# Expert-weight split in the prelude: staging loads and scratch stores moved from half-expert to per-chunk granularity

A Trainium2 kernel in raw Bass, reviewed for correctness before it was run.

## The reference

~~~python
import numpy as np
import jax
import jax.numpy as jnp
def _softmax(x, axis=-1):
    return jax.nn.softmax(x, axis=axis)
def _gelu(x):
    return jax.nn.gelu(x, approximate=True)
def _silu(x):
    return jax.nn.silu(x)
def _sigmoid(x):
    return jax.nn.sigmoid(x)
def _layernorm(x, axis=-1, eps=1e-05):
    m = jnp.mean(x, axis=axis, keepdims=True)
    v = jnp.var(x, axis=axis, keepdims=True)
    return (x - m) / jnp.sqrt(v + eps)
def _scatter_add(tgt, idx, src, axis=0):
    return tgt.at[idx].add(src)
def _segment_sum(src, seg, n):
    return jax.ops.segment_sum(src, seg, n)
kernel_name = 'mk_adaln_ffn_d2_seqx_r4_fa6ca3'
def setup_inputs(seed: int=0):
    np.random.seed(seed)
    _w = jnp.asarray
    def _rec_inputs():
        import jax
        import jax.numpy as jnp
        _rk = jax.random.key(seed)
        x = -1.394e-06 + 0.9999 * jax.random.normal(jax.random.fold_in(_rk, 1), (4, 512, 512), jnp.float32)
        _lenS = 512 - jax.random.randint(jax.random.fold_in(_rk, 7), (4,), 0, max(1, 512 // 4) + 1, jnp.int32)
        _lenS2 = 512 - jax.random.randint(jax.random.fold_in(_rk, 8), (4,), 0, max(1, 512 // 4) + 1, jnp.int32)
        cond_2048 = -0.00499425 + 1.0058 * jax.random.normal(jax.random.fold_in(_rk, 11), (4, 512), jnp.float32)
        return (x, cond_2048)
    x, cond_2048 = _rec_inputs()
    def _L0_cond_setup():
        import jax, jax.numpy as jnp
        import numpy as np
        B, T, D = (16, 128, 512)
        key = jax.random.key(seed)
        k0, k1, k2, k3 = jax.random.split(key, 4)
        scale = 1.0 / np.sqrt(D)
        return {'initial_state': jax.random.normal(k0, (B, D), jnp.float32), 'inputs': jax.random.normal(k1, (B, T, D), jnp.float32), 'W_ih': jax.random.normal(k2, (D, 3 * D), jnp.float32) * scale, 'W_hh': jax.random.normal(k3, (D, 3 * D), jnp.float32) * scale, 'b_ih': jnp.zeros((3 * D,), jnp.float32), 'b_hh': jnp.zeros((3 * D,), jnp.float32)}
    _L0_cond_all = _L0_cond_setup()
    _L0_cond_in = {k: v for k, v in _L0_cond_all.items() if k in ('W_ih', 'W_hh', 'b_ih', 'b_hh')}
    del _L0_cond_all
    def _L0_ffn_setup():
        import jax, jax.numpy as jnp
        import numpy as np
        NUM_EXPERTS = 8
        RANK = 16
        TOP_K = 2
        SCALING = 32.0 / RANK
        IN_F = 512
        OUT_F = 512
        key = jax.random.key(seed)
        k1, k2, k3, k4, k5 = jax.random.split(key, 5)
        B, T = (4, 512)
        x = jax.random.normal(k1, (B, T, IN_F), dtype=jnp.float32)
        bound_w = 1.0 / np.sqrt(IN_F)
        weight = jax.random.uniform(k2, (OUT_F, IN_F), jnp.float32, -bound_w, bound_w)
        lora_A = jax.random.uniform(k3, (NUM_EXPERTS, RANK, IN_F), jnp.float32, -bound_w, bound_w)
        lora_B = 0.02 * jax.random.normal(k4, (NUM_EXPERTS, OUT_F, RANK), dtype=jnp.float32)
        router_w = jax.random.uniform(k5, (NUM_EXPERTS, IN_F), jnp.float32, -bound_w, bound_w)
        return {'x': x, 'weight': weight, 'lora_A': lora_A, 'lora_B': lora_B, 'router_w': router_w}
    _L0_ffn_all = _L0_ffn_setup()
    _L0_ffn_in = {k: v for k, v in _L0_ffn_all.items() if k in ('weight', 'lora_A', 'lora_B', 'router_w')}
    del _L0_ffn_all
    def _L1_cond_setup():
        import jax, jax.numpy as jnp
        import numpy as np
        N, C, L_IN, L_OUT = (32, 64, 512, 512)
        key = jax.random.key(seed)
        k1, k2 = jax.random.split(key)
        inp = jax.random.normal(k1, (N, C, L_IN), dtype=jnp.float32)
        grid = jax.random.uniform(k2, (N, L_OUT), dtype=jnp.float32) * 2.0 - 1.0
        return {'input': inp, 'grid': grid, 'padding_mode': 1, 'align_corners': 1}
    _L1_cond_all = _L1_cond_setup()
    _L1_cond_in = {k: v for k, v in _L1_cond_all.items() if k in ()}
    del _L1_cond_all
    def _L1_ffn_setup():
        import jax, jax.numpy as jnp
        import numpy as np
        NUM_EXPERTS = 8
        TOP_K = 2
        key = jax.random.key(seed)
        ks = jax.random.split(key, 7)
        B, S, H, I, E = (4, 512, 512, 512, NUM_EXPERTS)
        sc = 0.02
        return {'hidden_states': jax.random.normal(ks[0], (B, S, H), dtype=jnp.float32), 'gate_w': jax.random.normal(ks[1], (E, H), dtype=jnp.float32) * sc, 'gate_b': jax.random.normal(ks[2], (E,), dtype=jnp.float32) * sc, 'w1': jax.random.normal(ks[3], (E, 2 * I, H), dtype=jnp.float32) * sc, 'b1': jax.random.normal(ks[4], (E, 2 * I), dtype=jnp.float32) * sc, 'w2': jax.random.normal(ks[5], (E, H, I), dtype=jnp.float32) * sc, 'b2': jax.random.normal(ks[6], (E, H), dtype=jnp.float32) * sc}
    _L1_ffn_all = _L1_ffn_setup()
    _L1_ffn_in = {k: v for k, v in _L1_ffn_all.items() if k in ('gate_w', 'gate_b', 'w1', 'b1', 'w2', 'b2')}
    del _L1_ffn_all
    return {'x': x, 'cond_2048': cond_2048, 'L0_cond_W_ih': _L0_cond_in['W_ih'], 'L0_cond_W_hh': _L0_cond_in['W_hh'], 'L0_cond_b_ih': _L0_cond_in['b_ih'], 'L0_cond_b_hh': _L0_cond_in['b_hh'], 'L0_ffn_weight': _L0_ffn_in['weight'], 'L0_ffn_lora_A': _L0_ffn_in['lora_A'], 'L0_ffn_lora_B': _L0_ffn_in['lora_B'], 'L0_ffn_router_w': _L0_ffn_in['router_w'], 'L1_ffn_gate_w': _L1_ffn_in['gate_w'], 'L1_ffn_gate_b': _L1_ffn_in['gate_b'], 'L1_ffn_w1': _L1_ffn_in['w1'], 'L1_ffn_b1': _L1_ffn_in['b1'], 'L1_ffn_w2': _L1_ffn_in['w2'], 'L1_ffn_b2': _L1_ffn_in['b2']}
def reference(x, cond_2048, L0_cond_W_ih, L0_cond_W_hh, L0_cond_b_ih, L0_cond_b_hh, L0_ffn_weight, L0_ffn_lora_A, L0_ffn_lora_B, L0_ffn_router_w, L1_ffn_gate_w, L1_ffn_gate_b, L1_ffn_w1, L1_ffn_b1, L1_ffn_w2, L1_ffn_b2):
    import jax
    import jax.numpy as jnp
    def _L0_cond_ref(initial_state, inputs, W_ih, W_hh, b_ih, b_hh):
        import jax, jax.numpy as jnp
        import numpy as np
        B, T, D = (16, 128, 512)
        def cell(h, x):
            gi = x @ W_ih + b_ih
            gh = h @ W_hh + b_hh
            i_r, i_z, i_n = jnp.split(gi, 3, axis=-1)
            h_r, h_z, h_n = jnp.split(gh, 3, axis=-1)
            r = jax.nn.sigmoid(i_r + h_r)
            z = jax.nn.sigmoid(i_z + h_z)
            n = jnp.tanh(i_n + r * h_n)
            h_new = (1.0 - z) * n + z * h
            return (h_new, h_new)
        xs = jnp.swapaxes(inputs, 0, 1)
        _, hs = jax.lax.scan(cell, initial_state, xs)
        return jnp.swapaxes(hs, 0, 1)
    def _L0_ffn_ref(x, weight, lora_A, lora_B, router_w):
        import jax, jax.numpy as jnp
        import numpy as np
        NUM_EXPERTS = 8
        RANK = 16
        TOP_K = 2
        SCALING = 32.0 / RANK
        IN_F = 512
        OUT_F = 512
        B, T, D = x.shape
        N = B * T
        base = jnp.einsum('btd,od->bto', x, weight)
        logits = jnp.einsum('btd,ed->bte', x, router_w)
        probs = jax.nn.softmax(logits, axis=-1)
        topk_vals, topk_idx = jax.lax.top_k(probs, TOP_K)
        topk_vals = topk_vals / topk_vals.sum(axis=-1, keepdims=True)
        w_dense = jnp.zeros((N, NUM_EXPERTS), dtype=x.dtype).at[jnp.arange(N)[:, None], topk_idx.reshape(N, TOP_K)].set(topk_vals.reshape(N, TOP_K))
        x_flat = x.reshape(N, D)
        Ax = jnp.einsum('nd,erd->ner', x_flat, lora_A)
        expert_out = jnp.einsum('ner,ne,eor->no', Ax, w_dense, lora_B) * SCALING
        return base + expert_out.reshape(B, T, OUT_F)
    def _L1_cond_ref(input, grid, padding_mode, align_corners):
        import jax, jax.numpy as jnp
        import numpy as np
        N, C, L_IN, L_OUT = (32, 64, 512, 512)
        L = input.shape[2]
        if align_corners:
            ix = (grid + 1.0) * 0.5 * (L - 1)
        else:
            ix = ((grid + 1.0) * L - 1.0) * 0.5
        x0 = jnp.floor(ix)
        w1 = ix - x0
        w0 = 1.0 - w1
        i0 = x0.astype(jnp.int32)
        i1 = i0 + 1
        i0c = jnp.clip(i0, 0, L - 1)
        i1c = jnp.clip(i1, 0, L - 1)
        v0 = jnp.take_along_axis(input, i0c[:, None, :], axis=2)
        v1 = jnp.take_along_axis(input, i1c[:, None, :], axis=2)
        if padding_mode:
            return w0[:, None, :] * v0 + w1[:, None, :] * v1
        else:
            m0 = ((i0 >= 0) & (i0 < L)).astype(input.dtype)
            m1 = ((i1 >= 0) & (i1 < L)).astype(input.dtype)
            return (w0 * m0)[:, None, :] * v0 + (w1 * m1)[:, None, :] * v1
    def _L1_ffn_ref(hidden_states, gate_w, gate_b, w1, b1, w2, b2):
        import jax, jax.numpy as jnp
        import numpy as np
        NUM_EXPERTS = 8
        TOP_K = 2
        B, S, H = hidden_states.shape
        x = hidden_states.reshape(-1, H)
        logits = x @ gate_w.T + gate_b
        top_vals, top_idx = jax.lax.top_k(logits, TOP_K)
        routing = jax.nn.softmax(top_vals.astype(jnp.float32), axis=-1).astype(x.dtype)
        out = jnp.zeros_like(x)
        E = w1.shape[0]
        for e in range(E):
            h = x @ w1[e].T + b1[e]
            x_glu = h[:, 0::2]
            x_lin = h[:, 1::2]
            y = x_glu * jax.nn.sigmoid(1.702 * x_glu) * (x_lin + 1.0)
            ye = y @ w2[e].T + b2[e]
            we = jnp.sum(routing * (top_idx == e), axis=-1)
            out = out + ye * we[:, None]
        return out.reshape(B, S, H)
    x = x + _L0_ffn_ref(_L0_cond_ref(cond_2048, x, L0_cond_W_ih, L0_cond_W_hh, L0_cond_b_ih, L0_cond_b_hh), L0_ffn_weight, L0_ffn_lora_A, L0_ffn_lora_B, L0_ffn_router_w)
    x = x + _L1_ffn_ref(_L1_cond_ref(x, cond_2048, 1, 1), L1_ffn_gate_w, L1_ffn_gate_b, L1_ffn_w1, L1_ffn_b1, L1_ffn_w2, L1_ffn_b2)
    return x
_drawn_inputs = setup_inputs
def setup_inputs(seed=0):
    import zlib
    import numpy as np
    out = dict(_drawn_inputs(seed))
    spreads = {'L0_cond_b_ih': (0.0, 0.1), 'L0_cond_b_hh': (0.0, 0.305)}
    factors = {'L1_ffn_gate_b': 3.988, 'L1_ffn_b1': 8.0, 'L1_ffn_b2': 4.114}
    for name, (base, spread) in spreads.items():
        noise = np.random.default_rng([zlib.crc32(name.encode()), seed]).standard_normal(out[name].shape)
        drawn = base * np.exp(spread * noise) if base else spread * noise
        out[name] = jnp.asarray(drawn.astype(out[name].dtype))
    for name, factor in factors.items():
        out[name] = (out[name] * factor).astype(out[name].dtype)
    return out
~~~

## The kernel before

This version passed the check below.

Parts that the change does not touch are left out, as marked.

~~~python
import numpy as np
import concourse.bass as bass
from concourse import mybir
from contextlib import ExitStack
F32 = mybir.dt.float32
F16 = mybir.dt.float16
I32 = mybir.dt.int32
U32 = mybir.dt.uint32
AX = mybir.AxisListType.X
ACT = mybir.ActivationFunctionType
ALU = mybir.AluOpType
B, T, D = 4, 512, 512
P = 128
K = D // P
TB = 64
NB = T // TB
N = B * TB
G3 = 3 * K
E = 8
RANK = 16
HALF = (K * 2 * D + K * D) // 2
UPW = K * 2 * D
CHUNK = 384
PER = HALF // CHUNK
GIB = G3 * N
LORA_SCALE = 32.0 / RANK
AS, WS = 16.0, 64.0
PS = AS * WS
FT = P
FB = T // FT
FN = B * FT
NT = (2 * FN + E * (P - 1)) // P
SLOT = 6
HEAD = 30
EVEN, ODD = (NT + 1) // 2, NT // 2
assert NT == 15 and HEAD + NT * SLOT <= FT
VISITS = (0, 7, 6, 5, 1, 4, 3, 2)
KEPT = (0, 4, 7)
FIRST, LATER = 16, 21
PARTS = ((0, 0), (1, 0), (0, 1))
UP = [(half, k, w, a) for half in range(2) for k in range(K) for w, a in PARTS + ((None, None),) * (k == K - 1)]
DOWN = [(k, w, a) for k in range(K) for w, a in PARTS] + [(None, None, None)]
LOW = [(k, w, a) for k in range(K) for w, a in PARTS]
GI = [(k, w, a) for k in range(K) for w, a in PARTS]
BASE = [(o, k, w, a) for o in range(K) for k in range(K) for w, a in PARTS]
SAMPLE = [(b, k, w, a) for b in range(B) for k in range(K) for w, a in PARTS]
BASE_CUT = {2: (0, 8), 3: (8, 16), 4: (16, 24), 6: (24, 32), 7: (32, 40), 8: (40, 48)}
SAMPLE_CUT = {11: (0, 6), 12: (6, 14), 13: (14, 22), 14: (22, 30), 15: (30, 39), 16: (39, 48)}
UP_CUT = {-1: (0, 5), 0: (5, 12), 1: (12, 19), 2: (19, 26)}
DOWN_CUT = {3: (0, 5), 4: (5, 13)}
RW = P + E
GRID_CHAIN = 2 + 3 * K
X_LO = [s + q for s in (13, 2 + FIRST, 2 + 2 * FIRST, 2 + 3 * FIRST, TB + 2, TB + 2 + LATER) for q in range(2)]
# ... lines 54 to 65 left out
GRID_AT = grid_steps()
# ... lines 67 to 69 left out
GIS = {v: pieces(G3, len(GI), n) for v, n in [(1, FIRST - 2)] + [(v, FIRST if v < 5 else LATER) for v in range(2, NB)]}
# ... lines 71 to 80 left out
def adaln_ffn_kernel(nc, x, h0, grid, w_ih, w_hh, b_ih, b_hh, w_base, lora_a, lora_b, w_router,
                     w_gate, b_gate, w_moe, b1, b2, ident, sel_all, iota_e, iota_f, out):
    scratch = nc.dram_tensor("moe_split", (2 * E, P, 2, HALF), F16).ap()
    gates_in = nc.dram_tensor("gates_in", (NB, P, GIB), F32).ap()
    up_rows = nc.dram_tensor("up_rows", (2, 2 * K * E, P), F16).ap()
    down_rows = nc.dram_tensor("down_rows", (E, 2, D), F16).ap()
    x_rows = nc.dram_tensor("x_rows", (NT * P, 2 * D), F16).ap()
    y_rows = nc.dram_tensor("y_rows", (NT * P, D), F32).ap()
    ctx = ExitStack()
    with ctx:
        def sb(name, shape, dt):
            return ctx.enter_context(nc.sbuf_tensor(name, shape, dt))
        def pb(name):
            return ctx.enter_context(nc.psum_tensor(name, [P, 512], F32))
        def sem(name):
            return ctx.enter_context(nc.semaphore(name))
        whh = sb("whh", [P, 2, K, 3 * D], F16)
        wih = sb("wih", [P, 2, K, 3 * D], F16)
        wm = sb("wm", [P, 2, 2, 2, HALF], F16)
        wbase = sb("wbase", [P, 2, K, D], F16)
        wlr = sb("wlr", [P, 2, K, RW], F16)
# ... lines 102 to 104 left out
        gi = sb("gi", [P, 2, G3, B, TB], F32)
        hxs = sb("hxs", [P, 2, 2, K, B, FT], F16)
        xr = sb("xr", [P, K, B, FT], F32)
        x1 = sb("x1", [P, K, B, FT], F32)
        x1s = sb("x1s", [P, 2, K, B, FT], F16)
        brow = sb("brow", [P, 2, 3 * D], F16)
        bg = sb("bg", [P, E], F32)
# ... lines 112 to 165 left out
        stage_l0 = xr_f[:, K * N:2 * K * N]
        wm32 = [wm[:, i].rearrange("p a b n -> p (a b n)").bitcast(F32) for i in range(2)]
        g_t, g_d, g_a, g_r = (x1_f[:, i * D:(i + 1) * D] for i in range(4))
        g_in, spare = (x1s_f32[:, i * D:(i + 1) * D] for i in (1, 3))
# ... lines 170 to 183 left out
        axw = sig.rearrange("p (b e r) -> p b e r", b=B, e=E)
        axs = unit(4).rearrange("p (a n) -> p a n", a=2)
        got = [[xr_f[:, b * D:(b + 1) * D], x1s_f32[:, b * D:(b + 1) * D]] for b in range(B)]
        bank_g = [pb(f"bank_g{i}") for i in range(2)]
        bank = [pb(f"bank{i}") for i in range(4)]
        bank_l = [pb(f"bank_l{i}") for i in range(2)]
        half_l = [bk[:, :].bitcast(F16).rearrange("p (a k n) -> p a k n", a=2, k=K) for bk in bank_l]
        bank_glu, bank_lin, bank_down = bank[0:3]
        bank_xt = bank[3][:, :].bitcast(F16).rearrange("p (a k n) -> p a k n", a=2, k=K)
        bank_yt = half_l[0]
        p_low = [bk[:, 0:2 * RW].rearrange("p (b c) -> p b c", c=RW) for bk in bank_l]
        p_log = bank[0][:, 0:B * E].rearrange("p (b e) -> p b e", e=E)
        p_rank = bank[1][:, 0:B * E].rearrange("p (b e) -> p b e", e=E)
        p_count = bank[1][:, B * E:(B + 1) * E]
        h = hh[:, :, 1:2].rearrange("p (k b) o -> p k (b o)", b=B)
        hs_cols, early_cols = (v[:, :, :].rearrange("p c s -> p (c s)") for v in (hs, hs_early))
        hs_new = hs[:, 0:2 * K * B].rearrange("p (g o) s -> p s g o", o=2)[:, :, :, 1]
        hs_hi, hs_lo = hs_new[:, 0], hs_new[:, 1]
        early_scan = hs_early[:, 0:2 * K * B, 0]
        early_hi = hs_early[:, 0:2 * K * B].rearrange("p (g o) s -> p s g o", o=2)[:, 0, :, 1]
        ext = xt[:, :, 5:8 * B:8]
        rows = xt[:, :, :].rearrange("p m (c o) -> p m c o", o=2)[:, :, :, 0]
        terms = xt[:, :, 0:8 * B].rearrange("p m (b i) -> p m b i", i=8)[:, :, :, 4:7]
        pairs = {n: v[:, :, :].rearrange("p a o -> p (a o)") for n, v in
                 (("r", rz[:, 0:K * B]), ("seq_n", seq_n), ("na", na), ("omz", omz), ("seq_h", seq_h), ("hh", hh))}
        names = """
            const_in bias_in l0_in x_in grid_in block_in row_stored zeroed
            setup_dve zero_set warm wih_hi whh_hi b2_hi b1_mm b1_hi l0_hi wih_split whh_split row_split l0_split moe_lo moe_hi
            h_hi h_ready gates_mm now_in rz_pre n_pre rz_done n_done gru_chain h_kept
            x_hi x_split gi_mm gi_done grid_chain grid_r grid_hi
            low_mm top_diff top_prob route_chain axw_done axt_mm ax_hi ax_lo l0_mm x1_done x1_hi x1_lo
            sample_mm x2_hi x2_lo x2t_mm x2t_out gate_mm pick_done rank_mm slots_done eid_done scattered
            xt_mm xt_out up_mm sig_done lin_done y_done y_hi y_lo yt_mm yt_out down_mm d_out
            scaled combined back_mm final_done out_stored
        """.split()
        S = {n: sem(n) for n in names}
        stage_in = [sem("stage_in_a"), sem("stage_in_b")]
        stored = [sem("stored_a"), sem("stored_b")]
        gi_stored = [sem("gi_stored_a"), sem("gi_stored_b")]
        gi_in = [sem("gi_in_a"), sem("gi_in_b")]
        up_in = [sem("up_in_a"), sem("up_in_b")]
        down_in = [sem("down_in_a"), sem("down_in_b")]
        rows_in = [sem("rows_in_a"), sem("rows_in_b")]
        y_stored = [sem("y_stored_a"), sem("y_stored_b")]
        gathered = [sem(f"gathered_{b}") for b in range(B)]
        wih_in = [sem(f"wih_in_{gate}") for gate in "rzn"]
        whh_in = [sem(f"whh_in_{gate}") for gate in "rzn"]
        block = ctx.enter_context(nc.Block())
        GRU_CHAIN = 5
        def part_of(w, q):
            return w.rearrange("p (k n) -> p k n", k=K)[:, :, q * D:(q + 1) * D]
        def strips(w, q, k):
            by_strip = whh[:, w, k].rearrange("p (j g m c) -> p g m j c", j=K, g=3, c=32)
            return by_strip[:, q]
        def up_at(at):
            return slice(at % HALF, at % HALF + D)
        def uses(f, h, par):
            return f * (ODD if par else EVEN) + h
        @block.sync
        def _(sp):
            for q in range(3):
                sp.dma_start(part_of(wm32[0], q), part_of(w_ih, q)).then_inc(wih_in[q], 16)
                if q == 0:
                    sp.dma_start(xv, x[0]).then_inc(S["x_in"], 16)
                    for dst, src in ((bi[:, :], b_ih), (bh[:, :], b_hh), (h_in, h0.rearrange("p k b -> p (k b)")),
                                     (b1s[:, :, :, :], b1), (b2f, b2),
                                     (bg[:, :], b_gate.to_broadcast([P, E]))):
                        sp.dma_start(dst, src).then_inc(S["bias_in"], 16)
            for q in range(3):
                sp.dma_start(part_of(wm32[1], q), part_of(w_hh, q)).then_inc(whh_in[q], 16)
            for dst, src in ((idt[:, :], ident), (iote[:, :], iota_e), (iotf[:, :], iota_f)):
                sp.dma_start(dst, src).then_inc(S["const_in"], 16)
            def load_x(v):
                sp.wait_ge(S["x_split"], v)
                sp.dma_start(xv, x[VISITS[v]]).then_inc(S["x_in"], 16)
            def load_half(n):
                sp.dma_start(wm32[0][:, n % 2 * HALF:(n % 2 + 1) * HALF], w_moe[n]).then_inc(stage_in[n % 2], 16)
            def load_l0(q):
                if q:
                    sp.wait_ge(S["l0_split"], q)
                if q < 2:
                    sp.dma_start(stage_l0, w_base[:, q * 2 * D:(q + 1) * 2 * D]).then_inc(S["l0_in"], 16)
                if q == 2:
                    sp.dma_start(stage_l0[:, 0:D], lora_a).then_inc(S["l0_in"], 16)
                    sp.dma_start(stage_l0[:, D:2 * D], lora_b).then_inc(S["l0_in"], 16)
                if q == 3:
                    sp.dma_start(stage_l0[:, 0:K * E], w_router.rearrange("p k e -> p (k e)")).then_inc(S["l0_in"], 16)
                    sp.dma_start(stage_l0[:, K * E:2 * K * E], w_gate.rearrange("p k e -> p (k e)")).then_inc(S["l0_in"], 16)
            def gi_half(v, q):
                sp.wait_ge(S["gi_done"], v * G3 + (q + 1) * (G3 // 2))
                at = 1 if v < 5 else 0
                m = slice(q * G3 // 2, (q + 1) * G3 // 2)
                sp.dma_start(gates_in[VISITS[v]].rearrange("p (m b t) -> p m b t", b=B, t=TB)[:, m], gi[:, at, m]
                             ).then_inc(gi_stored[q], 16)
            load_x(1)
            sp.wait_ge(S["wih_split"], 3)
            load_half(0)
            load_half(1)
            load_x(2)
            sp.dma_start(g_in, grid[0:1].to_broadcast([P, D])).then_inc(S["grid_in"], 16)
            load_l0(0)
            sp.wait_ge(S["zero_set"], 1)
            for j in range(NT):
                sp.dma_start(x_rows[j * P:(j + 1) * P], zeros).then_inc(S["zeroed"], 16)
            for s in range(FT):
                v, at, n = visit(s)
                if v is not None:
                    if at == 4 and v + 2 < NB:
                        load_x(v + 2)
                    if v not in KEPT and at == n // 2:
                        gi_half(v, 0)
                    if v not in KEPT and at == n - 1:
                        gi_half(v, 1)
                if s % 32 == 5 and s // 32 + 1 < B:
                    sp.wait_ge(S["grid_chain"], s // 32 * GRID_CHAIN + 1)
                    sp.dma_start(g_in, grid[s // 32 + 1:s // 32 + 2].to_broadcast([P, D])).then_inc(S["grid_in"], 16)
                if s - 3 in L0_AT[:3]:
                    load_l0(L0_AT.index(s - 3) + 1)
                if s == 94:
                    sp.wait_ge(S["row_split"], 1)
                    sp.dma_start(down_rows[:, :, :], b2_split).then_inc(S["row_stored"], 16)
                if s == 100:
                    sp.wait_ge(S["row_split"], 2)
                    for a in range(2):
                        sp.dma_start(up_rows[a], b1_split[:, a]).then_inc(S["row_stored"], 16)
                if s % PER == PER - 1:
                    n = s // PER
                    sp.wait_ge(S["moe_lo"], (n + 1) * PER)
                    sp.dma_start(scratch[n], wm[:, 1, n % 2]).then_inc(stored[n % 2], 16)
                    if n + 2 < 2 * E:
                        load_half(n + 2)
            for q in range(2):
                sp.wait_ge(stored[q], 16 * E)
                sp.wait_ge(gi_stored[q], 16 * 5)
            sp.wait_ge(S["row_stored"], 16 * 3)
            sp.wait_ge(S["zeroed"], 16 * NT)
            experts = scratch.rearrange("(e h) p l n -> e p h l n", h=2)
            up_bias = up_rows.rearrange("a (e g) n -> e a (g n)", e=E)
            def expert_of(j):
                e = sp.value_load(eid[0:1, j:j + 1], min_val=0, max_val=E - 1)
                return bass.ds(e, 1)
            def load_up(f, j):
                par = j % 2
                if f or j > 1:
                    sp.wait_ge(S["up_mm"], 2 * (f * NT + max(j - 1, 0)))
                e = expert_of(j)
                sp.dma_start(wm[:, par, 0], experts[e, :, 0]).then_inc(up_in[par], 16)
                sp.dma_start(wm[:, par, 1, :, 0:UPW - HALF], experts[e, :, 1, :, 0:UPW - HALF]).then_inc(up_in[par], 16)
                sp.dma_start(brow[0:2, par, 0:2 * D], up_bias[e]).then_inc(up_in[par], 16)
            def load_down(f, j):
                par = j % 2
                if f or j > 1:
                    sp.wait_ge(S["down_mm"], f * NT + max(j - 1, 0))
                e = expert_of(j)
                sp.dma_start(wm[:, par, 1, :, UPW - HALF:], experts[e, :, 1, :, UPW - HALF:]).then_inc(down_in[par], 16)
                sp.dma_start(brow[0:2, par, 2 * D:], down_rows[e]).then_inc(down_in[par], 16)
            def load_rows(f, j):
                if f or j > 1:
                    sp.wait_ge(S["xt_mm"], f * NT + max(j - 1, 0))
                sp.dma_start(xg[j % 2], x_rows[j * P:(j + 1) * P]).then_inc(rows_in[j % 2], 16)
            def store_y(f, j):
                sp.wait_ge(S["d_out"], f * NT + j + 2)
                sp.dma_start(y_rows[j * P:(j + 1) * P], yo[j % 2]).then_inc(y_stored[j % 2], 16)
            def gi_load(q, half):
                sp.dma_start(gi[:, half].rearrange("p m b t -> p (m b t)"), gates_in[q]).then_inc(gi_in[half], 16)
            for f in range(FB):
                g = f + 1
                if g < FB:
                    sp.wait_ge(S["h_ready"], g * FT + 1)
                    gi_load(2 * g + 1, 1)
                if f:
                    sp.wait_ge(S["back_mm"], f * B)
                    sp.wait_ge(S["combined"], f * B)
                    for b in range(B):
                        sp.wait_ge(gathered[b], f * 32)
                else:
                    sp.wait_ge(S["l0_split"], 4)
                    sp.wait_ge(S["x_split"], NB)
                for q in range(2):
                    sp.dma_start(xr[:, :, :, q * TB:(q + 1) * TB], x[2 * f + q].rearrange("p k (b t) -> p k b t", b=B)
                                 ).then_inc(S["block_in"], 16)
                sp.wait_ge(S["eid_done"], f + 1)
                load_up(f, 0)
                sp.wait_ge(S["scattered"], (f + 1) * B * 2 * 16)
                load_rows(f, 0)
                load_down(f, 0)
                load_up(f, 1)
                load_rows(f, 1)
                load_down(f, 1)
                for j in range(NT):
                    if j + 2 < NT:
                        load_up(f, j + 2)
                        load_rows(f, j + 2)
                    if j and j + 1 < NT:
                        load_down(f, j + 1)
                    if j:
                        store_y(f, j - 1)
                    if j == 6 and g + 1 < FB:
                        sp.wait_ge(S["h_ready"], g * FT + TB + 1)
                        gi_load(2 * g + 2, 0)
                store_y(f, NT - 1)
                sp.wait_ge(S["final_done"], (f + 1) * B)
                for q in range(2):
                    sp.dma_start(out[2 * f + q].rearrange("p k (b t) -> p k b t", b=B), x1[:, :, :, q * TB:(q + 1) * TB]
                                 ).then_inc(S["out_stored"], 16)
            sp.wait_ge(S["out_stored"], 16 * 2 * FB)
        @block.tensor
        def _(pe):
# ... lines 392 to 468 left out
            def head(s, f):
                if s == 0:
                    pe.wait_ge(S["h_kept"], (f + 1) * FT + 1)
                    low(f, 0)
                if s == 1:
# ... lines 474 to 512 left out
            def up(f, h, par, u):
# ... lines 514 to 521 left out
                for n in range(*UP_CUT[u]):
# ... lines 523 to 528 left out
                    else:
                        at = k * 2 * D + half * D
                        mm(bk[:, :], xgt[0][:, a, k], wm[:, par, at // HALF, w, up_at(at)], start=(c == 0), stop=False)
            def turn_y(f, h, par):
                pe.wait_ge(S["y_lo"], f * NT + (2 * h + par) + 1)
# ... lines 534 to 537 left out
            def down(f, h, par, u):
# ... lines 539 to 543 left out
                for n in range(*DOWN_CUT[u]):
# ... lines 545 to 548 left out
                    else:
                        mm(bank_down[:, :], yt[:, a, k], wm[:, par, 1, w, up_at(UPW + k * D)],
                           start=(n == 0), stop=False)
            def slot(f, h, par, u, first=False, more=True):
# ... lines 553 to 571 left out
            def blk(g, gru_on):
                f = g - 1
                def step(s):
                    if gru_on:
                        gru(g * FT + s)
                for s in range(HEAD):
                    step(s)
                    head(s, f)
                for u in range(SLOT):
                    step(HEAD + u)
                    slot(f, 0, 0, u, first=True)
                for it in range(ODD - 1):
                    for par in (1, 0):
                        for u in range(SLOT):
                            step(it * 2 * SLOT + (HEAD + SLOT + (1 - par) * SLOT + u))
                            slot(f, it + (1 - par), par, u)
                for j in (NT - 2, NT - 1):
                    for u in range(SLOT):
                        step(HEAD + j * SLOT + u)
                        slot(f, j // 2, j % 2, u, more=j + 1 < NT)
                for i in range(FT - HEAD - NT * SLOT):
                    step(HEAD + NT * SLOT + i)
                    last_down(f, i)
            pe.wait_ge(S["x_split"], 1)
            for m in range(G3):
                if m % K == 0:
                    pe.wait_ge(S["wih_split"], m // K + 1)
                for j in range(len(GI)):
                    gi_piece(0, m, j)
            pe.wait_ge(S["whh_split"], 3)
            for s in range(FT):
                gru(s)
                v, at, n = visit(s)
                if v is not None:
                    if at == 0 or (v, at) == (1, 2):
                        pe.wait_ge(S["x_split"], v + 1) if GIS[v][at] else None
                    for m, j in GIS[v][at]:
                        gi_piece(v, m, j)
                if s == 96:
                    pe.wait_ge(S["const_in"], 16 * 3)
                    nc.tensor.transpose(bank_l[1][0:2 * K * E, 0:P], b1s[:, :, :, :].rearrange("p e g k -> p (e g k)"), idt[:, :]
                                        ).then_inc(S["b1_mm"], 1)
            pe.wait_ge(S["l0_split"], 4)
            pe.wait_ge(S["grid_chain"], B * GRID_CHAIN)
            for g in range(1, FB):
                blk(g, True)
            blk(FB, False)
        @block.scalar
        def _(act):
            def run(dst, src, func, **kw):
                return nc.scalar.activation(dst, src, func, **kw)
            def gates_now(t, col):
                act.wait_ge(S["n_pre"], t)
                now = gi[:, col // TB, :, :, col % TB:col % TB + 1]
                run(ext[:, 0:2 * K].unsqueeze(3), now[:, 0:2 * K], ACT.Copy)
                run(seq_n[:, :, 1:2].rearrange("p (k b) o -> p k b o", b=B), now[:, 2 * K:], ACT.Copy
                    ).then_inc(S["now_in"], 1)
            def gru_rz(t):
                act.wait_ge(S["rz_pre"], t + 1)
                run(rz[:, :, 1:2].rearrange("p a o -> p (a o)"), pre[:, :, :].rearrange("p m b -> p (m b)"),
                    ACT.Sigmoid, scale=1 / PS).then_inc(S["rz_done"], 1)
            def gru_n(t):
                act.wait_ge(S["n_pre"], t + 1)
                run(seq_h[:, :, 0:1], na[:, :, 1:2], ACT.Tanh, scale=1 / PS).then_inc(S["n_done"], 1)
            def gru(t, col):
                gru_rz(t)
                gru_n(t)
                if col is not None:
                    gates_now(t + 1, col)
            def gi_out(v, m):
                act.wait_ge(S["gi_mm"], v * G3 + (m + 1))
                if m % (G3 // 2) == 0 and v in (2, 3, 4, 6, 7):
                    act.wait_ge(gi_stored[m // (G3 // 2)], 16 * (v - 1 if v < 5 else v - 2))
                run(gi[:, 1 if 0 < v < 5 else 0, m], bank[m % len(bank)][:, 0:N].rearrange("p (b t) -> p b t", b=B),
                    ACT.Identity, bias=bi[:, m:m + 1]).then_inc(S["gi_done"], 1)
            def x_hi(v):
                act.wait_ge(S["x_in"], v * 16 + 16)
                if v > 1:
                    act.wait_ge(S["gi_mm"], v * G3 - G3)
                run(xs[v % 2][:, 0], xv, ACT.Copy, scale=AS).then_inc(S["x_hi"], 1)
            def moe_hi(c):
                q = c // PER
                if c % PER == 0:
                    act.wait_ge(stage_in[q % 2], (q // 2 + 1) * 16)
                    if q > 1:
                        act.wait_ge(stored[q % 2], (q // 2) * 16)
                at = c % PER * CHUNK
                run(wm[:, 1, q % 2, 0, at:at + CHUNK], wm32[0][:, q % 2 * HALF + at:q % 2 * HALF + at + CHUNK],
                    ACT.Copy, scale=WS).then_inc(S["moe_hi"], 1)
            def grid_hi(i):
                b, k = i // K, i % K
                act.wait_ge(S["grid_chain"], b * GRID_CHAIN + 2 + 3 * k + 2)
                if i == (B - 1) * K:
                    act.wait_ge(S["zeroed"], 16 * NT)
                run(g_r, g_a, ACT.Relu, scale=-WS, bias=ws_col[:, 0:1]).then_inc(S["grid_r"], 1)
                act.wait_ge(S["grid_r"], i + 1)
                run(gm[:, 0, b, k], g_r, ACT.Copy).then_inc(S["grid_hi"], 1)
            def l0_hi(q):
                act.wait_ge(S["l0_in"], (16, 32, 64, 96)[q])
                if q < 2:
                    run(wbase[:, 0, 2 * q:2 * q + 2].rearrange("p k n -> p (k n)"), stage_l0, ACT.Copy, scale=WS
                        ).then_inc(S["l0_hi"], 1)
                if q == 2:
                    run(wlr[:, 0, :, 0:P], stage_l0[:, 0:D].rearrange("p (k n) -> p k n", k=K), ACT.Copy, scale=WS)
                    run(wlb[:, 0], stage_l0[:, D:2 * D], ACT.Copy, scale=WS).then_inc(S["l0_hi"], 1)
                if q == 3:
                    run(wlr[:, 0, :, P:], stage_l0[:, 0:K * E].rearrange("p (k n) -> p k n", k=K), ACT.Copy, scale=WS)
                    run(wgs[:, 0], stage_l0[:, K * E:2 * K * E].rearrange("p (k n) -> p k n", k=K), ACT.Copy, scale=WS
                        ).then_inc(S["l0_hi"], 1)
            def prelude(s):
                v, at, n = visit(s)
                if s == 0:
                    x_hi(1)
                    run(id16[:, :], idt[:, :], ACT.Copy)
                if s == 90:
                    run(b2_split[:, 0], b2f, ACT.Copy, scale=WS).then_inc(S["b2_hi"], 1)
                moe_hi(s)
                if v is not None:
                    for m in (ended(v, at - 1) if at else []) + (ended(v, at) if at == n - 1 else []):
                        gi_out(v, m)
                    if s + 1 in X_LO[0::2]:
                        x_hi(v + 1)
                b, j = GRID_AT.get(s - 1, (0, 0))
                if j and j % 3 == 0:
                    grid_hi(b * K + (j - 2) // 3)
                if s + 1 in L0_AT:
                    l0_hi(L0_AT.index(s + 1))
                if s == 97:
                    act.wait_ge(S["b1_mm"], 1)
                    act.wait_ge(S["row_stored"], 16)
                    run(b1_split[:, 0], bank_l[1][0:2 * K * E, 0:P], ACT.Copy, scale=WS).then_inc(S["b1_hi"], 1)
            def head(s, f):
                if s in (3, 20):
                    which = int(s == 20)
                    act.wait_ge(S["top_diff"], f * 2 + which + 1)
                    run(tpr[:, which], tdf[:, :, :], ACT.Sigmoid, scale=1 / PS).then_inc(S["top_prob"], 1)
                if s == 5:
                    act.wait_ge(S["axt_mm"], f + 1)
                    run(axs[:, 0], bank_l[0][:, :], ACT.Copy, scale=LORA_SCALE / WS).then_inc(S["ax_hi"], 1)
                if s in (7, 11):
                    q = int(s == 11)
                    act.wait_ge(S["x1_done"], f * 4 + 2 * q + 2)
                    run(x1s[:, 0, 2 * q:2 * q + 2], x1[:, 2 * q:2 * q + 2], ACT.Copy, scale=AS).then_inc(S["x1_hi"], 1)
                if s in (12, 14, 15, 16):
                    b = (12, 14, 15, 16).index(s)
                    act.wait_ge(S["sample_mm"], f * B + b + 1)
                    run(x2s[b][:, 0], bank[b][:, :], ACT.Copy, scale=1 / WS).then_inc(S["x2_hi"], 1)
                if s in (13, 15, 16, 17):
                    b = (13, 15, 16, 17).index(s)
                    act.wait_ge(S["x2t_mm"], f * B + b + 1)
                    if b > 1:
                        act.wait_ge(S["gate_mm"], f * B + b - 1)
                    run(xgt[b % 2], half_l[b % 2], ACT.Copy).then_inc(S["x2t_out"], 1)
                if s == HEAD - 2:
                    act.wait_ge(S["gate_mm"], f * B + B)
                    rows_out(f, 0, 0)
            def rows_out(f, h, par):
                act.wait_ge(S["xt_mm"], f * NT + (2 * h + par) + 1)
                run(xgt[0], bank_xt, ACT.Copy).then_inc(S["xt_out"], 1)
            def down_out(f, h, par):
                act.wait_ge(S["down_mm"], f * NT + (2 * h + par) + 1)
# ... lines 733 to 757 left out
            def blk(g, gru_on):
                f = g - 1
                def step(s):
                    if gru_on:
                        gru(g * FT + s, s + 1 if s + 1 < FT else None)
                for s in range(HEAD):
                    step(s)
# ... lines 765 to 775 left out
                for j in (NT - 2, NT - 1):
                    for u in range(SLOT):
                        step(HEAD + j * SLOT + u)
                        slot(f, j // 2, j % 2, u, more=j + 1 < NT)
                for i in range(FT - HEAD - NT * SLOT):
                    step(HEAD + NT * SLOT + i)
                    end(f, i)
                if gru_on and g + 1 < FB:
                    act.wait_ge(gi_in[0], 16 * g)
                    gates_now((g + 1) * FT, 0)
            act.wait_ge(S["warm"], 1)
            run(warm, warm, ACT.Sigmoid)
            for q in range(3):
                act.wait_ge(wih_in[q], 16)
                run(part_of(wih[:, 0].rearrange("p k n -> p (k n)"), q), part_of(wm32[0], q), ACT.Copy,
                    scale=WS).then_inc(S["wih_hi"], 1)
                if q == 0:
                    x_hi(0)
            act.wait_ge(S["setup_dve"], 2)
            for q in range(3):
                act.wait_ge(whh_in[q], 16)
                for k in range(K):
                    run(strips(0, q, k), part_of(wm32[1], q)[:, k].rearrange("p (m j c) -> p m j c", m=K, c=32),
                        ACT.Copy, scale=WS).then_inc(S["whh_hi"], 1)
                for m in range(q * K, (q + 1) * K):
# ... lines 801 to 804 left out
            gates_now(0, 0)
            for s in range(FT):
                ends = s + 1 in (TB, FT)
                gru(s, None if ends else s + 1)
                prelude(s)
                if ends:
                    act.wait_ge(S["gi_done"], 5 * G3 if s + 1 == TB else NB * G3)
                    gates_now(s + 1, (s + 1) % FT)
            for g in range(1, FB):
                blk(g, True)
            blk(FB, False)
        @block.vector
        def _(dve):
            V = nc.vector
# ... lines 819 to 845 left out
            def x_lo(v, q):
# ... lines 847 to 849 left out
                if q:
                    i.then_inc(S["x_split"], 1)
            def moe_lo(c):
                q = c // PER
                at = c % PER * CHUNK
                dve.wait_ge(S["moe_hi"], c + 1)
                stt_(wm[:, 1, q % 2, 1, at:at + CHUNK], wm32[0][:, q % 2 * HALF + at:q % 2 * HALF + at + CHUNK],
                     WS, wm[:, 1, q % 2, 0, at:at + CHUNK], ALU.mult, ALU.subtract).then_inc(S["moe_lo"], 1)
            def l0_lo(q, half):
                dve.wait_ge(S["l0_hi"], q + 1)
# ... lines 860 to 893 left out
            def prelude(s):
                v, at, n = visit(s)
                moe_lo(s)
                if s in X_LO:
                    x_lo(v + 1, X_LO.index(s) % 2)
# ... lines 899 to 1035 left out
            def blk(g, gru_on):
                f = g - 1
                def step(s):
                    if gru_on:
                        gru(g * FT + s)
                for s in range(HEAD):
                    step(s)
# ... lines 1043 to 1051 left out
                for j in (NT - 2, NT - 1):
                    for u in range(SLOT):
                        step(HEAD + j * SLOT + u)
                        slot(f, j // 2, j % 2, u)
                for i in range(FT - HEAD - NT * SLOT):
                    step(HEAD + NT * SLOT + i)
                    end(f, i)
# ... lines 1059 to 1066 left out
            for q in range(3):
                dve.wait_ge(S["wih_hi"], q + 1)
                stt_(part_of(wih[:, 1].rearrange("p k n -> p (k n)"), q), part_of(wm32[0], q), WS,
                     part_of(wih[:, 0].rearrange("p k n -> p (k n)"), q), ALU.mult, ALU.subtract
                     ).then_inc(S["wih_split"], 1)
# ... lines 1072 to 1087 left out
            for q in range(3):
                for k in range(K):
                    dve.wait_ge(S["whh_hi"], q * K + k + 1)
                    for m in range(K):
                        i = stt_(strips(1, q, k)[:, m], part_of(wm32[1], q)[:, k, m * P:(m + 1) * P].rearrange(
                            "p (j c) -> p j c", c=32), WS, strips(0, q, k)[:, m], ALU.mult, ALU.subtract)
                i.then_inc(S["whh_split"], 1)
            for s in range(FT):
                gru(s)
                prelude(s)
# ... lines 1098 to 1101 left out
        def _(pool):
            Q = nc.gpsimd
# ... lines 1104 to 1124 left out
            def blk(g, gru_on):
# ... lines 1126 to 1131 left out
                def steps(lo, hi):
                    if gru_on:
                        for s in range(lo, hi):
                            keep(s + g * FT, g % 2, s)
                end = HEAD + NT * SLOT
                steps(0, 23)
# ... lines 1138 to 1141 left out
                for b in range(B):
                    steps(end + 2 + b, end + 3 + b)
                    gather(f, b)
                steps(end + 2 + B, FT)
            Q.memset(warm, 0.0).then_inc(S["warm"], 1)
            for n in ("h_kept", "d_out"):
# ... lines 1148 to 1150 left out
            Q.memset(zeros, 0.0).then_inc(S["zero_set"], 1)
            for s in range(FT):
                keep(s, 0, s)
            for g in range(1, FB):
                blk(g, True)
            blk(FB, False)
def kernel(**inputs):
# ... lines 1158 to 1167 left out
    w2 = a["L1_ffn_w2"].transpose(0, 2, 1).reshape(E, K, P, D).transpose(0, 2, 1, 3).reshape(E, P, K * D)
    moe = _np.concatenate([w1, w2], axis=2).reshape(E, P, 2, HALF).transpose(0, 2, 1, 3).reshape(2 * E, P, HALF)
    b1 = a["L1_ffn_b1"].reshape(E, K, P, 2).transpose(2, 0, 3, 1)
    arrays = {
# ... lines 1172 to 1183 left out
        "b_gate": a["L1_ffn_gate_b"].reshape(1, E),
        "w_moe": moe,
        "b1": b1,
        "b2": a["L1_ffn_b2"],
# ... lines 1188 to 1194 left out
    args = [nc.dram_tensor(f"in_{k}", v.shape, _mybir.dt.from_np(v.dtype), kind="ExternalInput").ap()
            for k, v in arrays.items()]
    out = nc.dram_tensor("out", (NB, P, K, N), F32, kind="ExternalOutput").ap()
# ... lines 1198 to 1202 left out
~~~

## The change

The prelude streams the float32 expert weights through a two-half staging buffer, splits them into high and low float16 parts, and stores the parts to DRAM scratch. The change cuts each half-expert transfer into eight 384-column chunks. A chunk is stored as soon as its low part is done, and the freed staging columns are refilled at once for the chunk sixteen steps later. The waits on `stage_in` and `stored` are rewritten to count chunks, so the split can follow the data closely and DMA traffic is spread evenly over the 128 steps.

~~~diff
--- before.py
+++ after.py
@@ -255,10 +255,16 @@
                 sp.dma_start(dst, src).then_inc(S["const_in"], 16)
             def load_x(v):
                 sp.wait_ge(S["x_split"], v)
                 sp.dma_start(xv, x[VISITS[v]]).then_inc(S["x_in"], 16)
-            def load_half(n):
-                sp.dma_start(wm32[0][:, n % 2 * HALF:(n % 2 + 1) * HALF], w_moe[n]).then_inc(stage_in[n % 2], 16)
+            def load_chunk(c):
+                q, at = c // PER % 2, c % PER * CHUNK
+                sp.dma_start(wm32[0][:, q * HALF + at:q * HALF + at + CHUNK], w_moe[c // PER][:, at:at + CHUNK]
+                             ).then_inc(stage_in[q], 16)
+            def store_chunk(c):
+                q, at = c // PER % 2, c % PER * CHUNK
+                sp.wait_ge(S["moe_lo"], c + 1)
+                sp.dma_start(scratch[c // PER][:, :, at:at + CHUNK], wm[:, 1, q, :, at:at + CHUNK]).then_inc(stored[q], 16)
             def load_l0(q):
                 if q:
                     sp.wait_ge(S["l0_split"], q)
                 if q < 2:
@@ -276,10 +282,10 @@
                 sp.dma_start(gates_in[VISITS[v]].rearrange("p (m b t) -> p m b t", b=B, t=TB)[:, m], gi[:, at, m]
                              ).then_inc(gi_stored[q], 16)
             load_x(1)
             sp.wait_ge(S["wih_split"], 3)
-            load_half(0)
-            load_half(1)
+            for c in range(2 * PER):
+                load_chunk(c)
             load_x(2)
             sp.dma_start(g_in, grid[0:1].to_broadcast([P, D])).then_inc(S["grid_in"], 16)
             load_l0(0)
             sp.wait_ge(S["zero_set"], 1)
@@ -305,16 +311,13 @@
                 if s == 100:
                     sp.wait_ge(S["row_split"], 2)
                     for a in range(2):
                         sp.dma_start(up_rows[a], b1_split[:, a]).then_inc(S["row_stored"], 16)
-                if s % PER == PER - 1:
-                    n = s // PER
-                    sp.wait_ge(S["moe_lo"], (n + 1) * PER)
-                    sp.dma_start(scratch[n], wm[:, 1, n % 2]).then_inc(stored[n % 2], 16)
-                    if n + 2 < 2 * E:
-                        load_half(n + 2)
+                store_chunk(s)
+                if s + 2 * PER < FT:
+                    load_chunk(s + 2 * PER)
             for q in range(2):
-                sp.wait_ge(stored[q], 16 * E)
+                sp.wait_ge(stored[q], 16 * E * PER)
                 sp.wait_ge(gi_stored[q], 16 * 5)
             sp.wait_ge(S["row_stored"], 16 * 3)
             sp.wait_ge(S["zeroed"], 16 * NT)
             experts = scratch.rearrange("(e h) p l n -> e p h l n", h=2)
@@ -650,12 +653,11 @@
                     act.wait_ge(S["gi_mm"], v * G3 - G3)
                 run(xs[v % 2][:, 0], xv, ACT.Copy, scale=AS).then_inc(S["x_hi"], 1)
             def moe_hi(c):
                 q = c // PER
-                if c % PER == 0:
-                    act.wait_ge(stage_in[q % 2], (q // 2 + 1) * 16)
-                    if q > 1:
-                        act.wait_ge(stored[q % 2], (q // 2) * 16)
+                act.wait_ge(stage_in[q % 2], (q // 2 * PER + c % PER + 1) * 16)
+                if q > 1:
+                    act.wait_ge(stored[q % 2], (q // 2 * PER - PER + c % PER + 1) * 16)
                 at = c % PER * CHUNK
                 run(wm[:, 1, q % 2, 0, at:at + CHUNK], wm32[0][:, q % 2 * HALF + at:q % 2 * HALF + at + CHUNK],
                     ACT.Copy, scale=WS).then_inc(S["moe_hi"], 1)
             def grid_hi(i):
~~~

## The check

The check is the build for the chip, then a run in the instruction-level simulator with its race detector on. The run must end, and the outputs must be finite and agree with the reference within bounds. The ways it can end:

A. it passes
B. a data race: two accesses to the same memory (SBUF, PSUM or DRAM) that nothing orders, a PSUM bank conflict among them
C. a semaphore race: a wait that different increments can meet, or an increment or clear that is not ordered with a wait and can change what the wait sees
D. deadlock or hang: instructions wait on each other for ever, whether the build finds the cycle, the simulator stops, or the run times out
E. NaN or inf turns up in an output or on the way
F. wrong values: finite, but they differ from the reference by more than the check allows
G. a read of memory that was never written or still holds another tile's data, or an access out of bounds
H. the build refuses the kernel: no space, an operand or instruction that the hardware rules do not allow, or a check of the builder such as low-precision accumulation
I. the chip stops the program with an error

## The review, before the run

Sizes: `HALF` = 3072, `CHUNK` = 384 and `PER` = 8, so 16 halves make 128 chunks, one per step of `FT`.

**Indices and shapes: safe.** `load_chunk` fills `wm32[0]` at `q * HALF + at`, the same columns that `moe_hi` and `moe_lo` read. `store_chunk` moves `[P, 2, 384]` on both sides. All 128 chunks are loaded (16 up front, 112 in the loop) and stored.

**Staging reuse (WAR): safe.** `load_chunk(s + 2 * PER)` follows `store_chunk(s)`, which waits `S["moe_lo"] >= s + 1`. `moe_lo` itself waits on `moe_hi`, so both readers of the old chunk are finished. The first loads still follow `wih_split >= 3`, so the `w_ih` staging is free.

**Deadlock: none found.** SP now waits on `moe_lo` every step instead of every eighth. ACT at step c needs the load and the store that SP issued at step c − 16. SP's waits on `gi_done`, `grid_chain`, `l0_split` and `row_split` keep their positions and run only a few steps ahead at most. The first 16 loads still precede `load_x(2)`, so DVE can reach `x_split` 2.

**Totals: safe.** Each parity gets 8 × 8 stores, and the final wait is `16 * E * PER` = 1024. The reads of `scratch` are therefore ordered after every store.

**Intermediate waits on `stage_in`: the least trusted place.** SP issues chunks 0 to 7 back to back, all with `.then_inc(stage_in[0], 16)`, and nothing waits between them. ACT then waits for `(q // 2 * PER + c % PER + 1) * 16`, which is 16 for chunk 0, 32 for chunk 1, and so on.

With eight DMAs in flight on one semaphore, 16 does not mean that chunk 0 has landed. The Trainium skill's page "DMA: Bandwidth & Descriptors" says that a DMA's 16 counts come from engines that finish independently. It adds that a later DMA's early counts can satisfy the wait for an earlier one, and that sharing a queue gives no completion order. For example, ten counts from chunk 0 and six from chunk 1 release `moe_hi(0)` while part of chunk 0 is still old. Later trips are the same: refills for up to eight chunks of one parity can be outstanding behind a partial threshold.

**Same pattern on `stored`.** Stores of chunks 0 to 7 all add to `stored[0]` with no completion wait between them. At c = 16, ACT waits for only 16 before it overwrites chunk 0's split columns in `wm[:, 1, 0]`. Counts from the stores of chunks 1 to 7 can meet that wait while chunk 0's store is still reading.

The old code had one load and one store outstanding per parity semaphore, each gated by the consumer before the next. The unchanged code keeps that discipline. `wih_in` and `whh_in` have one semaphore per gate because their three loads are issued without an intervening wait on the earlier load and awaited one by one. `zeroed` has many DMAs on one semaphore, but the waits shown use the full 16 × 15. `row_stored >= 16` is safe because the later two stores are gated by `row_split` 2. The new waits are the only visible partial thresholds with several DMAs in flight.

**Numerics:** the arithmetic is unchanged, and with in-order completion the values would be right.

A detector that follows semaphore increments should stop at the first `stage_in` wait in `moe_hi`. It might instead report the unordered DMA write and ACT read of `wm32[0]`. The kernel passes only if DMAs of one queue are modelled as completing in order.

Chances: A 14%, B 9%, C 71%, D 2%, E 0.5%, F 1%, G 1%, H 1%, I 0.5%.
Forecast: C

## The result

The version failed with a semaphore race.

~~~text
SemaphoreRace: Activation (I-43710) waits for semaphore $180 stage_in_a >= 16, which can be met by SP (I-71) (incremented it to 16) and also by SP (I-78) (incremented it to 128): on hardware the wait may pass after either.
~~~

## Why

The fault is in the pairing of the new loads with the new wait in `moe_hi`. Before its step loop, the sync engine runs `for c in range(2 * PER): load_chunk(c)`. Chunks 0 to 7 all have `q` = 0, so eight DMAs in a row end in `.then_inc(stage_in[q], 16)` on `stage_in_a`. Nothing waits between them.

ACT then waits with `act.wait_ge(stage_in[q % 2], (q // 2 * PER + c % PER + 1) * 16)`. For c = 0 this is (0 + 0 + 1) × 16 = 16. No other chunk of this parity gives 16, so the wait named in the message is the one in `moe_hi(0)`.

The other numbers agree. Eight loads raise the semaphore to 16, 32, and so on up to 8 × 16 = 128. The ninth load of this parity, chunk 16, follows `store_chunk(0)`. That waits for `moe_lo` >= 1, which lies behind `moe_hi(0)`. So 128 is the most that can be reached before the wait passes. I-71 (to 16) and I-78 (to 128) are seven apart, which fits chunks 0 and 7.

The eight DMAs have no completion order, so the value 16 does not identify chunk 0. Increments from chunks 1 to 7 can also meet the wait.

The same holds at later chunks. At c = 7 the threshold is 128, but by then the refill for chunk 16 may be in flight on the same semaphore. Its counts can stand in for missing ones.

The `stored` wait has the same form. At c = 16 it asks for `stored[0]` >= 16, while the stores of chunks 0 to 7 may all be in flight, 128 in total. The message names only `stage_in_a`. Whether the checker would also report `stored` is not shown.

The version before kept at most one load in flight on each `stage_in` semaphore and at most one store on each `stored` semaphore. The next one was issued only after the consumer's wait.

No repair is shown. The smallest one that the evidence supports keeps the chunk-sized transfers and waits for whole halves (not run):

~~~python
if c % PER == 0:
    act.wait_ge(stage_in[q % 2], (q // 2 + 1) * PER * 16)
    if q > 1:
        act.wait_ge(stored[q % 2], q // 2 * PER * 16)
~~~

Each threshold then equals every increment issued so far on that semaphore. The next load or store of that parity is issued only after `moe_hi` of the half that waited. No other set of increments can meet the wait, so this removes the cause and does not merely silence the check. A wait on the full total of several DMAs is a form the earlier version already passed: 15 DMAs on `zeroed` and a wait for `16 * NT`.

It should not deadlock. The loads for the half starting at c = 16 are issued at steps 0 to 7 of the sync engine's loop.

To let ACT start chunk by chunk, each of the 16 staging slots could be given its own `stage_in` and its own `stored` semaphore, so that each has at most one DMA in flight (not run).

The addressing in `load_chunk` and `store_chunk`, the wait on `moe_lo` and the final wait of `16 * E * PER` have nothing to do with the fault. That last wait already asks for the full total.

The evidence does not settle whether any value came out wrong in the simulator, or whether another fault lies behind this one.

## On a chip

It can do harm on a chip. The Trainium skill's page "DMA: Bandwidth & Descriptors" says that two DMAs in flight on one semaphore can let a wait pass before the first has fully landed, with stale data observed on trn2. Here ACT could then split stale staging columns, and by the same reasoning overwrite split columns whose store is still reading; no chip run of this kernel is shown.

## The review in hindsight

The review was right and named the line. The deciding step was counting the DMAs in flight per semaphore: "SP issues chunks 0 to 7 back to back, all with `.then_inc(stage_in[0], 16)`, and nothing waits between them." It set that beside the threshold of 16 for chunk 0 and concluded that 16 need not mean that chunk 0 had landed. It also predicted that the detector would stop "at the first `stage_in` wait in `moe_hi`", which is the wait of 16 in the message.

Comparing with the old code supported this. One load and one store per parity had been gated by the consumer, and the change removed that gate without adding semaphores. The review also separated the full-total waits on `zeroed` and at the end from the partial ones, which kept it from blaming the final `stored` wait.

## What to carry to other kernels

When a transfer is cut into smaller DMAs, count again how many can be in flight on each semaphore at each wait. If more than one can be, a threshold below the total that can have been issued before the wait passes does not say which of them has landed, unless each DMA left uncounted is issued only after a wait for all the counted ones. Either have the consumer wait for the full total before the next is issued, or give each slot in flight its own semaphore and check that a slot's next DMA is issued after the wait for its last one. Check both directions: the load wait, and the store wait that frees the buffer for reuse.
